# A change to a kernel

A Trainium2 kernel in raw Bass. Each change is traced through the code before it is run; then its result is given, and at the end why.

## The kernel

This version passes the check below. Parts that the changes do not touch are left out, as marked.

~~~python
from contextlib import ExitStack
import concourse.bass as bass
from concourse import mybir
P = 128
F32 = mybir.dt.float32
F16 = mybir.dt.float16
I32 = mybir.dt.int32
U32 = mybir.dt.uint32
ALU = mybir.AluOpType
ACT = mybir.ActivationFunctionType
AX_X = mybir.AxisListType.X
NEG = -3.0e38
LN_EPS = 1e-5
ROUND = 12582912.0
W_SCALE = 256.0
A_SCALE = 16.0
class Chain:
    def __init__(self, engine, sem):
        self.engine, self.sem, self.n = engine, sem, 0
    def restart(self):
        self.engine.sem_clear(self.sem)
        self.n = 0
# ... lines 23 to 26 left out
def build(nc, x, ctx, g_xattn, g_ffn, wq, wk, gamma_raw, gate_w, w1, w3, w2, sw1, sw3, sw2,
          fgate_w, fup_w, fdown_w, out):
    B, S, D = x.shape
    C = ctx.shape[2]
    E, _, I = w1.shape
    T = B * S
    TT = T // P
    R = S // P
    KD = D // P
    TOPK = int(S * 0.3)
    KI = (I + P - 1) // P
    I_LAST = I - (KI - 1) * P
    SLOTS = 2 * TT + E
    E2 = 2
    stack = ExitStack()
    with stack:
        def sb(name, shape, dt=F32):
            return stack.enter_context(nc.sbuf_tensor(name, shape, dt))
        def sem(name):
            return stack.enter_context(nc.semaphore(name))
        PS = stack.enter_context(nc.psum_tensor("PS", [P, 8, 512], F32))
        bank = [PS[:, i, :] for i in range(8)]
        X = sb("X", [P, TT, D])
        BIG = sb("BIG", [P, 34816])
        WORK = sb("WORK", [P, 9728])
        ident = sb("ident", [P, P])
# ... lines 53 to 57 left out
        def carve(region, name, at, shape, dt=F32):
            n = 1
            for s in shape[1:]:
                n *= s
            size = n * (2 if dt == F16 else 4)
            words = (size + 3) // 4
            assert at % 4 == 0 and at // 4 + words <= region.shape[1], (name, at, size)
            v = region[0:shape[0], at // 4:at // 4 + words]
            if dt != F32:
                v = v.bitcast(dt)
            if len(shape) == 3:
                v = v.rearrange("p (a b) -> p a b", b=shape[2])
            elif len(shape) == 4:
                v = v.rearrange("p (a b c) -> p a b c", b=shape[2], c=shape[3])
            elif len(shape) == 5:
                v = v.rearrange("p (a b c d) -> p a b c d", b=shape[2], c=shape[3], d=shape[4])
            return v
# ... lines 75 to 81 left out
        pool_chain = sem("pool_chain")
# ... lines 83 to 90 left out
        sim = carve(WORK, "sim", 0, [P, R, S])
# ... lines 92 to 94 left out
        topw = carve(WORK, "topw", 20480, [P, S])
        sig = carve(WORK, "sig", 22528, [P, 2, S])
        wqk = carve(WORK, "wqk", 26624, [P, 2, P])
        wqkT = carve(WORK, "wqkT", 27648, [P, 2, P])
        AL = carve(WORK, "AL", 28672, [P, TT])
        BE = carve(WORK, "BE", 28736, [P, TT])
# ... lines 101 to 106 stand in the diff
        coef_ok = sem("coef_ok")
        qk_mm = sem("qk_mm")
        qk_sb = sem("qk_sb")
        sim_mm = sem("sim_mm")
        sim_sb = sem("sim_sb")
        sig_sb = sem("sig_sb")
        xmix = sem("xmix")
# ... lines 114 to 119 stand in the diff
            link(v.tensor_scalar(a, var, LN_EPS, None, ALU.add))
            link(v.tensor_scalar(y.bitcast(I32), a.bitcast(I32), -0.5, 1597463007.0, ALU.mult, ALU.add))
            for _ in range(4):
                link(v.tensor_tensor(b, y, y, ALU.mult))
# ... lines 124 to 135 left out
        W2 = BIG[:, E * W13N // 2:E * (W13N + W2N) // 2].bitcast(F16)
# ... lines 137 to 140 left out
        split_h = sem("split_h")
        split_l = sem("split_l")
        pad_ok = sem("pad_ok")
        CHUNKS = [(0, 0, 2), (0, 2, 2), (1, 0, 2), (1, 2, 2), (2, 0, 1), (2, 1, 1), (2, 2, 1)]
        NCH = len(CHUNKS)
# ... lines 146 to 166 left out
        def load_slot(sp, n, src):
            for j in range(NCH):
                sp.wait_ge(split_l, n * NCH + (1 + max(j - NBUF + 1, 0)))
                sp.dma_start(chunk_stage(j), chunk_src(j, src)).then_inc(stage_in[j % NBUF], 16)
        def split_hi(act, n, slot):
            for j in range(NCH):
                act.wait_ge(stage_in[j % NBUF], n * (16 * PER_BUF[j % NBUF]) + 16 * (j // NBUF + 1))
                nc.scalar.activation(chunk_stage(j), chunk_stage(j), ACT.Copy, scale=W_SCALE).then_inc(split_s, 1)
                act.wait_ge(split_s, n * NCH + (j + 1))
                nc.scalar.activation(chunk_dst(j, slot, 0), chunk_stage(j), ACT.Copy).then_inc(split_h, 1)
        def split_lo(pool, n, slot):
            for j in range(NCH):
                pool.wait_ge(split_h, n * NCH + (j + 1))
                nc.gpsimd.tensor_tensor(chunk_dst(j, slot, 1), chunk_stage(j), chunk_dst(j, slot, 0),
                                        ALU.subtract).then_inc(split_l, 1)
        def expert_src(e):
            return w1[e, :, :], w3[e, :, :], w2[e, :, :]
        def shared_src(h):
            return sw1[:, h * I:(h + 1) * I], sw3[:, h * I:(h + 1) * I], sw2[h * I:(h + 1) * I, :]
        def a_sync(sp):
            sp.dma_start(wqk[:, 0, :], wq).then_inc(wqk_in, 16)
            sp.dma_start(wqk[:, 1, :], wk).then_inc(wqk_in, 16)
            sp.dma_start(ctx_tok, ctx_rows).then_inc(ctx_in, 16)
# ... lines 190 to 201 stand in the diff
            link(nc.gpsimd.memset(ident[:, :], 0.0))
# ... lines 203 to 210 stand in the diff
            link(nc.scalar.activation(GATES[:, 0:4], GATES[:, 0:4], ACT.Tanh))
            nc.scalar.activation(GATES[:, 4:5], GATES[:, 4:5], ACT.Sigmoid).then_inc(gates_ok, 1)
            for c in range(4):
                act.wait_ge(ctxT_mm, c + 1)
# ... lines 215 to 243 stand in the diff
            for c in range(4):
                for j in range(4):
                    ins = nc.tensor.transpose(bank[c][:, j * P:(j + 1) * P], ctx_tok[:, c * 4 + j, :], ident[:, :])
                ins.then_inc(ctxT_mm, 1)
            pe.wait_ge(wqk_in, 32)
            for j in range(2):
# ... lines 250 to 271 stand in the diff
            dve.wait_ge(gates_ok, 1)
            link(v.tensor_tensor(GATES[:, 6:7], GATES[:, 0:1], GATES[:, 4:5], ALU.mult))
            link(v.tensor_tensor(GATES[:, 5:6], GATES[:, 0:1], GATES[:, 6:7], ALU.subtract))
            link(v.tensor_scalar(GATES[:, 6:7], GATES[:, 6:7], 0.5, None, ALU.mult))
# ... lines 276 to 303 stand in the diff
        hid = carve(WORK, "hid", 11264, [P, 2, KI * P])
        hT = carve(WORK, "hT", 14336, [P, 2, 2, KI * P], F16)
        yo = carve(WORK, "yo", 17408, [P, 2, D])
# ... lines 307 to 329 left out
        ONES = sb("ONES", [P, P], F16)
        IOTA = sb("IOTA", [P, SLOTS])
# ... lines 332 to 338 left out
        const_ok = sem("const_ok")
# ... lines 340 to 378 left out
        SH, MO = Unit("sh"), Unit("mo")
# ... lines 380 to 419 left out
        def dve_hid(dve, q, up, u):
            dve.wait_ge(q.sil_ok, u + 1)
            nc.vector.scalar_tensor_tensor(hid[:, up, 0:I], bank[3 + up][:, 0:I], A_SCALE / W_SCALE, sil[:, up, :],
                                           ALU.mult, ALU.mult).then_inc(q.hid_ok, 1)
        def dve_thl(dve, q, up, u):
            dve.wait_ge(q.th_hi, u + 1)
            nc.vector.tensor_tensor(hT[:, up, 1, :], bank[5][:, 0:KI * P], hT[:, up, 0, :], ALU.subtract).then_inc(q.th_lo, 1)
        def b_constants(pool, link):
# ... lines 428 to 431 left out
            link(g.memset(ONES[:, :], 1.0))
            link(g.iota(IOTAI, pattern=[[1, SLOTS]], base=0, channel_multiplier=0))
# ... lines 434 to 444 stand in the diff
            with sp.Fori(0, TT // 2) as j:
# ... lines 446 to 454 stand in the diff
            sp.dma_start(slotmap, map_dram.rearrange("(s p) o -> s (p o)", p=P)).then_inc(map_in, 16)
            for p in range(2):
                sp.nop().then_inc(yst[p], 16)
            with sp.Fori(0, SLOTS // 2) as j:
                for p in range(2):
# ... lines 460 to 467 stand in the diff
                for k in range(2):
                    nc.gpsimd.indirect_dma_start(map_dram, bass.IndirectOffsetOnAxis(ap=POS[:, k, t:t + 1], axis=0),
                                                 TOK[:, t:t + 1], None).then_inc(map_done, 16)
            pool.wait_ge(idx_ok, 1)
            def fetch(j, p, first):
# ... lines 473 to 475 left out
                nc.gpsimd.tensor_copy(idx1[:, p:p + 1], IDX[:, bass.ds(j * 2 + p, 1)]).then_inc(idx1_ok, 1)
# ... lines 477 to 496 left out
        def b_scalar(act):
# ... lines 498 to 515 left out
            act_thi(act, SH, 1, 2 * TT - 3)
            act_sil(act, SH, 0, 2 * TT - 2)
# ... lines 518 to 525 stand in the diff
            act_hi(act, MO, 0, 0)
            def slot(j, p, first, last):
# ... lines 528 to 549 left out
        def b_tensor(pe):
            pe.wait_ge(x1_ok, TT)
            pe.wait_ge(gatew_in, 16)
            for k in range(KD):
                ins = nc.tensor.transpose(bank[7][:, k * E:(k + 1) * E], gatew[:, k * P:(k + 1) * P], ident[0:E, 0:E])
# ... lines 555 to 561 stand in the diff
                pe.wait_ge(SH.th_lo, u + 1)
                if h == 0:
                    pe.wait_ge(SH.y_out, t)
                ins = pe_y(SH, h, E - 2 + h, bank[6], h == 0, h == 1)
                if h == 1:
                    ins.then_inc(SH.y_mm, 1)
# ... lines 568 to 767 left out
        H = D // HD
        G = C // HD
        HG = H // G
# ... lines 771 to 786 left out
        SOFT_SCALE = 1.0 / float(HD) ** 0.5
# ... lines 788 to 794 left out
        t_mm = sem("t_mm")
        t_hi = sem("t_hi")
# ... lines 797 to 802 left out
        b_mm = sem("b_mm")
        exp_ok = sem("exp_ok")
        pv_mm = sem("pv_mm")
        o_sb = sem("o_sb")
        o_ok = sem("o_ok")
        x3_ok = sem("x3_ok")
# ... lines 809 to 828 left out
        def c_sync(sp):
# ... lines 830 to 842 left out
            def batch(b, last):
                if not last:
                    sp.wait_ge(v_ok, b * G + G)
                    load_ctx(b + 1)
                for g in range(G):
# ... lines 848 to 853 stand in the diff
                        sp.wait_ge(t_free, tuse(b, "q", R - 1) + 1)
                    for gg in {5: (0, 1, 2, 3), 6: (4, 5), 7: (6,)}[g]:
                        sp.wait_ge(b_mm, (b * G + gg + 1) * 2 * HG)
                        stack_group(b + 1, gg)
# ... lines 858 to 872 stand in the diff
            pool.wait_ge(v_ones, 1)
            def values(b, g):
                nc.gpsimd.nop(nofuse=True)
# ... lines 876 to 884 left out
        def c_scalar(act):
# ... lines 886 to 901 left out
            def batch(b, last):
                for g in range(G):
                    for tp in range(2):
                        n = (b * G + g) * 2 + tp
                        for h in range(HG):
                            act.wait_ge(b_mm, n * HG + (h + 1))
                            nc.scalar.activation(PB[:, tp, 2 * h:2 * h + 2, :], BPAIR[h % 2], ACT.Exp,
                                                 scale=SOFT_SCALE).then_inc(exp_ok, 1)
                            if tp == 0 and h == 3 and not (last and g == G - 1):
                                maxima(b, g, (g + 1) % 2)
                            if tp == 1 and h == 0 and g > 0:
                                out_copy(b, g - 1)
                            if tp == 1 and h == 3 and not last:
                                if g == 1:
                                    hi_ctx(b)
                                if 1 <= g <= R:
                                    hi_q(b, g - 1)
                out_copy(b, G - 1)
# ... lines 920 to 928 left out
        def c_tensor(pe):
# ... lines 930 to 983 left out
            def batch(b, last, first=False):
# ... lines 985 to 1027 left out
        def c_vector(dve):
# ... lines 1029 to 1043 left out
            def lo(b, kind, i, dst, src, hi):
# ... lines 1045 to 1075 left out
            def batch(b, last):
                for g in range(G):
                    u = b * G + g
                    for tp in range(2):
                        ahead = not (last and g >= G - 2)
                        for h in range(HG):
                            if ahead:
                                max_slot(u + 2, g, tp, h)
                            if tp == 0 and h == 1 and not last and 1 <= g <= R:
                                norm(b + 1, g - 1)
                            if tp == 1 and h == 2 and g > 0:
                                out_add(b, g - 1)
                            if tp == 1 and h == 3 and not last:
                                if g == 1:
                                    lo_ctx(b)
                                if 1 <= g <= R:
                                    lo_q(b, g - 1)
                out_add(b, G - 1)
# ... lines 1094 to 1107 left out
            dve.wait_ge(o_ok, B * G)
            v.nop().then_inc(x3_ok, 1)
        v_ones = sem("v_ones")
        oo_ok = sem("oo_ok")
        F = fgate_w.shape[0]
        QB = 32
        NB = D // QB
        FT = F // P
        FCH = F // D
        TINY = 1e-30
# ... lines 1118 to 1141 stand in the diff
                self.q_ok = sem(f"{name}_q_ok")
                self.up_ok = sem(f"{name}_up_ok")
                self.n_ok = sem(f"{name}_n_ok")
                self.dq_ok = sem(f"{name}_dq_ok")
                self.t_mm = sem(f"{name}_t_mm")
                self.t_hi = sem(f"{name}_t_hi")
                self.t_lo = sem(f"{name}_t_lo")
        QW, QX, QH = Quant("qw"), Quant("qx"), Quant("qh")
# ... lines 1150 to 1159 left out
        def scales(link, src, sc, n, back):
            v = nc.vector
            link(v.tensor_reduce(sc[:, 0, :], blocks(src), AX_X, ALU.max, apply_absolute_value=True))
            link(v.tensor_scalar(sc[:, 0, :], sc[:, 0, :], 1.0 / 448.0, TINY, ALU.mult, ALU.max))
            link(v.tensor_scalar(sc[:, 2, :], sc[:, 0, :], -back, None, ALU.mult))
            return v.reciprocal(sc[:, 1, :], sc[:, 0, :])
        def round_e4m3(link, q, e):
            v = nc.vector
            link(v.tensor_scalar(e.bitcast(I32), e.bitcast(I32), 0x7F800000, 0x00400000, ALU.bitwise_and, ALU.bitwise_or))
            link(v.scalar_tensor_tensor(q, e, LEAST, q, ALU.max, ALU.add))
            return v.scalar_tensor_tensor(q, e, LEAST, q, ALU.max, ALU.subtract)
        def pool_q(pool, s, n, x, sc, nb):
            pool.wait_ge(s.inv_ok, n)
            nc.gpsimd.tensor_tensor(blocks(x), blocks(x), spread(sc[:, 1, :], nb), ALU.mult).then_inc(s.q_ok, 1)
        def pool_dq(pool, s, n, x, sc, nb):
            pool.wait_ge(s.n_ok, n)
            nc.gpsimd.tensor_tensor(blocks(x), blocks(x), spread(sc[:, 2, :], nb), ALU.mult).then_inc(s.dq_ok, 1)
# ... lines 1177 to 1213 stand in the diff
            def quant_h(n, p):
                pool_q(pool, QH, n + 1, hq[:, p, :], hsc, F // QB)
                pool_dq(pool, QH, n + 1, hq[:, p, :], hsc, F // QB)
# ... lines 1217 to 1220 left out
                    quant_h(j * 2 + p, p)
            quant_x(TT - 1, 1)
# ... lines 1223 to 1238 stand in the diff
                nc.scalar.activation(fxT[:, p, 0, :], bank[7], ACT.Copy).then_inc(QX.t_hi, 1)
            def gates(n):
                for c in range(FCH):
                    act.wait_ge(gu_mm, n * FCH + (c + 1))
                    nc.scalar.activation(sg[:, c % 2, :], bank[2 * (c % 2)], ACT.Silu, scale=FSCALE).then_inc(sg_ok, 1)
            def quant_h(n, p):
                for c in range(FCH):
                    act.wait_ge(QH.t_mm, n * FCH + (c + 1))
                    nc.scalar.activation(fhT[:, 0, 4 * c:4 * c + 4, :], bank[4 + c % 2].rearrange("p (k f) -> p k f", k=4),
                                         ACT.Copy).then_inc(QH.t_hi, 1)
# ... lines 1249 to 1257 left out
            with act.Fori(0, TT // 2 - 1) as j:
                for p in range(2):
# ... lines 1260 to 1263 left out
                    act_up(act, QH, n + 1, hq[:, 1 - p, :], he)
            gates(TT - 1)
            quant_h(TT - 2, 0)
# ... lines 1267 to 1284 stand in the diff
                    ins = nc.tensor.transpose(bank[7][:, k * P:(k + 1) * P], fx[:, p, k * P:(k + 1) * P], ident[:, :])
                ins.then_inc(QX.t_mm, 1)
            def gates(n, p, first):
                pe.wait_ge(QX.t_lo, n + 1)
                for c in range(FCH):
                    if not (first and c < 2):
                        pe.wait_ge(h_ok, n * FCH + (c - 1))
                    for w, b in ((GW, 2 * (c % 2)), (UW, 2 * (c % 2) + 1)):
                        i = 0
# ... lines 1294 to 1300 stand in the diff
                pe.wait_ge(QH.dq_ok, n + 1)
                for c in range(FCH):
                    if c >= 2:
                        pe.wait_ge(QH.t_lo, n * FCH + (c - 1))
# ... lines 1305 to 1307 left out
                    ins.then_inc(QH.t_mm, 1)
                pe.wait_ge(x4_ok, n + 1)
                i = 0
                for k in range(FT):
# ... lines 1312 to 1324 stand in the diff
                    gates(n, 1 - p, False)
# ... lines 1326 to 1330 left out
        def d_vector(dve):
# ... lines 1332 to 1357 stand in the diff
                dve.wait_ge(fxn_ok, n + 1)
                scales(link, fx[:, p, :], xsc, NB, A_SCALE).then_inc(QX.inv_ok, 1)
            def x_second(n, p):
                dve.wait_ge(QX.up_ok, n + 1)
                round_e4m3(link, fx[:, p, :], fe).then_inc(QX.n_ok, 1)
            def x_third(n, p):
                dve.wait_ge(QX.t_hi, n + 1)
                v.tensor_tensor(fxT[:, p, 1, :], bank[7], fxT[:, p, 0, :], ALU.subtract).then_inc(QX.t_lo, 1)
            def hidden(n, p, c):
                dve.wait_ge(sg_ok, n * FCH + (c + 1))
# ... lines 1368 to 1380 left out
            def add(n):
# ... lines 1382 to 1418 left out
        def end_sync(sp):
# ... lines 1420 to 1422 left out
            sp.wait_ge(out_done, 16 * B)
        @block.sync
        def _(sp):
# ... lines 1426 to 1432 stand in the diff
            a_gpsimd(pool)
# ... lines 1434 to 1478 left out
~~~

## The check

Each version is built for the chip and then run in the instruction-level simulator with its race detector on. The run must end, and the outputs must be finite and agree with the reference within bounds. A version can fail by a data race, a semaphore race, a deadlock, NaN or inf, wrong values, a read of memory that it has not written, or a refusal by the build. The simulator fills memory that was never written with NaN and refuses most reads of bytes that still belong to an earlier tile. The race detector takes semaphore waits and drains, with what follows from them, as order. Queue order serves between TensorE's matmuls and transposes, except in the row-tile case below; on another engine it does not order a compute instruction's write after an earlier compute instruction's read, whatever the distance. It also counts as data races, when nothing orders them, two engines on one PSUM bank and 32-partition quadrant, reads included; two matmuls from different row tiles of one tiling mode into one bank and quadrant; and two Pool instructions in which different Q7 cores both read or both write the same 16 partitions, the cores being counted from each operand's start partition. A wait on an engine's compute instruction covers its earlier compute instructions. Most reads of SBUF or PSUM bytes last written under another tensor's name are refused, padding included.

## Change 1, to the kernel above

~~~diff
--- before.py
+++ after.py
@@ -101,6 +101,17 @@
         top8 = carve(WORK, "top8", 28800, [P, 8])
         th = carve(WORK, "th", 28832, [P, R])
         bnst = carve(WORK, "bnst", 28864, [P, 6])
+        srow = [carve(WORK, f"srow{i}", 37632 + i * 4 * R, [P, R]) for i in range(9)]
+        th_try, spread_, step, gain, count0, count1, diff, outside, rank = srow
+        smv = carve(WORK, "smv", 37632 + 36 * R, [P, R, 2])
+        top16 = carve(WORK, "top16", 37632 + 44 * R, [P, R, 2 * 8])
+        pick = carve(WORK, "pick", 37632 + 108 * R, [P, R, 2 * 8])
+        missed = carve(WORK, "missed", 37632 + 172 * R, [P, R], F16)
+        misses = carve(WORK, "misses", 37632 + 174 * R, [P, 1])
+        missed_any = carve(WORK, "missed_any", 37632 + 175 * R, [P, 1], I32)
+        WINDOW = 2 * 8
+        AIM = TOPK - (WINDOW + 1) / 2.0
+        TRIES = 3
         SIM_SCALE = 1.0 / (float(C // 4) ** 0.5 * 4)
         ctxT_mm = sem("ctxT_mm")
         ctxT_sb = sem("ctxT_sb")
@@ -114,6 +125,8 @@
         adj_ok = sem("adj_ok")
         adjT_mm = sem("adjT_mm")
         x1_ok = sem("x1_ok")
+        missed_ok = sem("missed_ok")
+        missed_mm = sem("missed_mm")
         def rsqrt(link, var, y, n):
             a, b = NEWT[:, 0, 0:n], NEWT[:, 1, 0:n]
             v = nc.vector
@@ -190,12 +203,30 @@
             sp.dma_start(GATES[:, 0:2], g_xattn.rearrange("(a n) -> a n", a=1).to_broadcast([P, 2])).then_inc(gates_in, 16)
             sp.dma_start(GATES[:, 2:4], g_ffn.rearrange("(a n) -> a n", a=1).to_broadcast([P, 2])).then_inc(gates_in, 16)
             sp.dma_start(GATES[:, 4:5], gamma_raw.rearrange("(a n) -> a n", a=1).to_broadcast([P, 1])).then_inc(gates_in, 16)
+            for p in range(2):
+                w_load(sp, 0, p)
             for b in range(B):
                 sp.dma_start(X[:, b * R:(b + 1) * R, :], x_rows[:, b * R:(b + 1) * R, :]).then_inc(x_in[b], 16)
-            with sp.Fori(0, E - 2) as e:
-                load_slot(sp, e, (w1[e, :, :], w3[e, :, :], w2[e, :, :]))
+            for p in range(2):
+                w_store(sp, 0, p)
+            with sp.Fori(0, 2) as b:
+                for c in (2, 3):
+                    w_load(sp, b, c)
+                for c in (4, 5):
+                    w_load(sp, b, c)
+                for c in (2, 3):
+                    w_store(sp, b, c)
+                for i in range(2):
+                    load_slot(sp, b * 2 + i, expert_src(b * 2 + i))
+                for c in (4, 5):
+                    w_store(sp, b, c)
+            for c in (2, 3):
+                w_load(sp, 2, c)
+            load_slot(sp, 4, expert_src(4))
+            for c in (2, 3):
+                w_store(sp, 2, c)
             for h in range(2):
-                load_slot(sp, E - 2 + h, shared_src(h))
+                load_slot(sp, 5 + h, shared_src(h))
         def a_gpsimd(pool):
             link = Chain(pool, pool_chain)
             nc.gpsimd.nop().then_inc(split_l, 1)
@@ -203,8 +234,21 @@
             nc.gpsimd.affine_select(out=ident[:, :], in_=ident[:, :], compare_op=ALU.not_equal, fill=1.0,
                                     base=0, pattern=[[-1, P]], channel_multiplier=1).then_inc(ident_ok, 1)
             b_constants(pool, link)
-            with pool.Fori(0, E) as e:
-                split_lo(pool, e, e)
+            w_pool(pool, 0, 0)
+            with pool.Fori(0, 2) as b:
+                w_pool(pool, b, 2)
+                w_pool(pool, b, 4)
+                for i in range(2):
+                    split_lo(pool, b * 2 + i, b * 2 + i)
+            w_pool(pool, 2, 2)
+            split_lo(pool, 4, 4)
+            for p in range(2):
+                pool.wait_ge(fw_st[p], 16 * NW // 2)
+            pool.wait_ge(split_l, 5 * NCH + 1)
+            pads(link, range(5, E))
+            nc.gpsimd.nop().then_inc(pad_ok, 1)
+            for h in range(2):
+                split_lo(pool, 5 + h, E - 2 + h)
         def a_scalar(act):
             link = Chain(act, act_chain)
             act.wait_ge(gates_in, 48)
@@ -215,29 +259,46 @@
                 nc.scalar.activation(ctxT[:, c * 512:(c + 1) * 512], bank[c][:, :], ACT.Copy).then_inc(ctxT_sb, 1)
             act.wait_ge(ctxT_mm, 5)
             nc.scalar.activation(wqkT.rearrange("p a b -> p (a b)"), bank[4][:, 0:2 * P], ACT.Copy).then_inc(ctxT_sb, 1)
-            act.wait_ge(coef_ok, 1)
-            def batch(b):
-                link.restart()
+            def head(b, first):
                 for i, (dst, src) in enumerate(((qT, bank[2]), (kT, bank[3]))):
                     act.wait_ge(qk_mm, b * 2 + (i + 1))
                     nc.scalar.activation(dst, src[:, :], ACT.Copy).then_inc(qk_sb, 1)
                 for r in range(R):
+                    act.wait_ge(sim_mm, b * R + (r + 1))
+                    nc.scalar.activation(sim[:, r, :], bank[4 + r][:, :], ACT.Copy).then_inc(sim_sb, 1)
+                if first:
+                    act.wait_ge(coef_ok, 1)
+                for r in range(R):
                     xt = X[:, b * R + r, :]
                     nc.scalar.activation(xt, xt, ACT.Identity, scale=AL[:, bass.ds(b * R + r, 1)],
                                          bias=BE[:, bass.ds(b * R + r, 1)]).then_inc(xmix, 1)
+            def sigmoids(b):
+                act.wait_ge(sim_sb, b * R + R)
                 for r in range(R):
-                    act.wait_ge(sim_mm, b * R + (r + 1))
-                    nc.scalar.activation(sim[:, r, :], bank[4 + r][:, :], ACT.Copy).then_inc(sim_sb, 1)
                     if r >= 2:
                         act.wait_ge(adj_ok, b * R + (r - 1))
-                    nc.scalar.activation(sig[:, r % 2, :], bank[4 + r][:, :], ACT.Sigmoid, scale=SIM_SCALE).then_inc(sig_sb, 1)
-            with act.Fori(0, B - 1) as b:
-                batch(b)
+                    nc.scalar.activation(sig[:, r % 2, :], sim[:, r, :], ACT.Sigmoid, scale=SIM_SCALE).then_inc(sig_sb, 1)
+            w_act_up(act, 0, 0)
+            head(0, True)
+            w_act_hi(act, 0, 0, True)
+            with act.Fori(0, 2) as b:
+                sigmoids(b)
+                head(b + 1, False)
+                for c in (2, 4):
+                    w_act_up(act, b, c)
+                    w_act_hi(act, b, c, False)
                 for i in range(2):
                     split_hi(act, b * 2 + i, b * 2 + i)
-            batch(B - 1)
-            for i in range(2):
-                split_hi(act, 2 * (B - 1) + i, 2 * (B - 1) + i)
+            sigmoids(2)
+            head(3, False)
+            w_act_up(act, 2, 2)
+            w_act_hi(act, 2, 2, False)
+            split_hi(act, 4, 4)
+            sigmoids(3)
+            for p in range(2):
+                act.wait_ge(fw_st[p], 16 * NW // 2)
+            for h in range(2):
+                split_hi(act, 5 + h, E - 2 + h)
         def a_tensor(pe):
             pe.wait_ge(ident_ok, 1)
             pe.wait_ge(ctx_in, 16)
@@ -250,22 +311,39 @@
                 ins = nc.tensor.transpose(bank[4][:, j * P:(j + 1) * P], wqk[:, j, :], ident[:, :])
             ins.then_inc(ctxT_mm, 1)
             pe.wait_ge(ctxT_sb, 5)
-            with pe.Fori(0, B) as b:
+            def head(b):
                 for i in range(2):
                     nc.tensor.matmul(bank[2 + i][:, :], wqkT[:, i, :], ctxT[:, bass.ds(b * S, S)],
                                      start=True, stop=True).then_inc(qk_mm, 1)
                 pe.wait_ge(qk_sb, b * 2 + 2)
                 for r in range(R):
                     nc.tensor.matmul(bank[4 + r][:, :], qT[:, r * P:(r + 1) * P], kT, start=True, stop=True).then_inc(sim_mm, 1)
+            def rest(b):
+                pe.wait_ge(missed_ok, b + 1)
+                nc.tensor.matmul(bank[0][:, 0:R], ONES[:, :], missed, start=True, stop=True).then_inc(missed_mm, 1)
                 pe.wait_ge(adj_ok, b * R + R)
                 for r in range(R):
                     for c in range(R):
                         ins = nc.tensor.transpose(bank[r][:, c * P:(c + 1) * P], sim[:, c, r * P:(r + 1) * P], ident[:, :])
                     ins.then_inc(adjT_mm, 1)
+            head(0)
+            w_transpose(pe, 0, 0, True)
+            pe.wait_ge(const_ok, 1)
+            with pe.Fori(0, 2) as b:
+                rest(b)
                 pe.wait_ge(x1_ok, b * R + R)
+                head(b + 1)
+                for c in (2, 4):
+                    w_transpose(pe, b, c, False)
+            rest(2)
+            pe.wait_ge(x1_ok, 3 * R)
+            head(3)
+            w_transpose(pe, 2, 2, False)
+            rest(3)
         def a_vector(dve):
             link = Chain(dve, dve_chain)
             v = nc.vector
+            w_scales(dve, link, 0, 0)
             for b in range(B):
                 dve.wait_ge(x_in[b], 16)
             stats(link, range(TT), bnst)
@@ -276,28 +354,103 @@
             link(v.tensor_scalar(AL, RSTD[:, :], GATES[:, 5:6], None, ALU.mult))
             link(v.scalar_tensor_tensor(BE, AL, -1.0, MV[:, :, 0], ALU.mult, ALU.mult))
             v.tensor_scalar(AL, AL, 1.0, None, ALU.add).then_inc(coef_ok, 1)
-            with dve.Fori(0, B) as b:
+            w_round(dve, link, 0, 0)
+            dve.wait_ge(const_ok, 1)
+            def search(b):
+                link.restart()
+                dve.wait_ge(sim_sb, b * R + R)
+                v.nop(nofuse=True)
+                for r in range(R):
+                    link(v.bn_stats(bnst, sim[:, r, :]))
+                    link(v.bn_aggr(smv[:, r, :], bnst))
+                link(v.tensor_scalar(spread_.bitcast(I32), smv[:, :, 1].bitcast(I32), 0.5, 532487669.0, ALU.mult, ALU.add))
+                link(v.scalar_tensor_tensor(th_try, spread_, 0.52, smv[:, :, 0], ALU.mult, ALU.add))
+                link(v.tensor_scalar(gain, spread_, 1.0 / (0.36 * S), None, ALU.mult))
+                for n in range(TRIES):
+                    count, last = (count0, count1) if n % 2 == 0 else (count1, count0)
+                    for r in range(R):
+                        link(v.tensor_scalar(topw, sim[:, r, :], th_try[:, r:r + 1], None, ALU.is_ge, ALU.add,
+                                             accum_out=count[:, r:r + 1]))
+                    if n:
+                        link(v.tensor_tensor(diff, count, last, ALU.subtract))
+                        link(v.scalar_tensor_tensor(diff, diff, -1.0, diff, ALU.mult, ALU.max))
+                        link(v.tensor_scalar(diff, diff, 1.0, None, ALU.max))
+                        link(v.reciprocal(diff, diff))
+                        link(v.scalar_tensor_tensor(step, step, -1.0, step, ALU.mult, ALU.max))
+                        link(v.tensor_tensor(gain, step, diff, ALU.mult))
+                    link(v.tensor_scalar(outside, count, -AIM, None, ALU.add))
+                    link(v.tensor_tensor(step, outside, gain, ALU.mult))
+                    link(v.tensor_tensor(outside, outside, outside, ALU.mult))
+                    link(v.tensor_scalar(outside, outside, WINDOW ** 2 / 4.0, None, ALU.is_gt))
+                    link(v.tensor_tensor(step, step, outside, ALU.mult))
+                    link(v.tensor_tensor(th_try, th_try, step, ALU.add))
+            def threshold(b):
                 link.restart()
                 for r in range(R):
-                    dve.wait_ge(sim_sb, b * R + (r + 1))
-                    v.nop(nofuse=True)
-                    src = sim[:, r, :]
-                    for n in range((TOPK - 1) // 8):
-                        link(v.max(top8, src))
-                        link(v.match_replace(topw, top8, src, NEG))
-                        src = topw
-                    link(v.max(top8, src))
-                    k = (TOPK - 1) % 8
+                    link(v.tensor_scalar(topw, sim[:, r, :], th_try[:, r:r + 1], None, ALU.is_ge, ALU.add,
+                                         accum_out=rank[:, r:r + 1]))
+                    link(v.scalar_tensor_tensor(topw, topw, NEG, sim[:, r, :], ALU.mult, ALU.add))
+                    link(v.max(top16[:, r, 0:8], topw))
+                    link(v.match_replace(topw, top16[:, r, 0:8], topw, NEG))
+                    link(v.max(top16[:, r, 8:16], topw))
+                link(v.tensor_scalar(rank, rank, -1.0, TOPK - 1.0, ALU.mult, ALU.add))
+                link(v.tensor_scalar(outside, rank, (1.0 - WINDOW) / 2.0, None, ALU.add))
+                link(v.tensor_tensor(outside, outside, outside, ALU.mult))
+                v.tensor_scalar(missed, outside, WINDOW ** 2 / 4.0, None, ALU.is_gt).then_inc(missed_ok, 1)
+                link(v.tensor_tensor(pick, IOTA[:, 0:WINDOW].unsqueeze(1).to_broadcast([P, R, WINDOW]),
+                                     rank.unsqueeze(2).to_broadcast([P, R, WINDOW]), ALU.is_equal))
+                link(v.tensor_tensor(pick, pick, top16, ALU.mult))
+                link(v.tensor_reduce(th, pick, AX_X, ALU.add))
+                dve.wait_ge(missed_mm, b + 1)
+                v.nop(nofuse=True)
+                link(v.tensor_reduce(misses, bank[0][:, 0:R], AX_X, ALU.add))
+                link(v.tensor_copy(missed_any, misses))
+                some = dve.value_load(missed_any[0:1, 0:1], min_val=0, max_val=P * R)
+                with dve.If(some > 0):
+                    for r in range(R):
+                        link.restart()
+                        link(v.tensor_copy(topw, sim[:, r, :]))
+                        with dve.Fori(0, (TOPK - 1) // 8):
+                            link.restart()
+                            link(v.max(top8, topw))
+                            link(v.match_replace(topw, top8, topw, NEG))
+                        link.restart()
+                        link(v.max(top8, topw))
+                        k = (TOPK - 1) % 8
+                        link(v.tensor_copy(th[:, r:r + 1], top8[:, k:k + 1]))
+                link.restart()
+            def mix(b):
+                for r in range(R):
                     dve.wait_ge(sig_sb, b * R + (r + 1))
-                    v.scalar_tensor_tensor(sim[:, r, :], sim[:, r, :], top8[:, k:k + 1], sig[:, r % 2, :],
+                    v.scalar_tensor_tensor(sim[:, r, :], sim[:, r, :], th[:, r:r + 1], sig[:, r % 2, :],
                                            ALU.is_ge, ALU.mult).then_inc(adj_ok, 1)
-                    dve.wait_ge(adj_ok, b * R + (r + 1))
+                dve.wait_ge(adj_ok, b * R + R)
                 for r in range(R):
                     xt = X[:, b * R + r, :]
                     dve.wait_ge(xmix, b * R + (r + 1))
                     link(v.scalar_tensor_tensor(xt, sim[:, r, :], GATES[:, 6:7], xt, ALU.mult, ALU.add))
                     dve.wait_ge(adjT_mm, b * R + (r + 1))
                     v.scalar_tensor_tensor(xt, bank[r][:, :], GATES[:, 6:7], xt, ALU.mult, ALU.add).then_inc(x1_ok, 1)
+            with dve.Fori(0, 2) as b:
+                search(b)
+                w_low(dve, b, 0)
+                threshold(b)
+                mix(b)
+                w_scales(dve, link, b, 2)
+                w_round(dve, link, b, 2)
+                w_scales(dve, link, b, 4)
+                w_low(dve, b, 2)
+                w_round(dve, link, b, 4)
+            search(2)
+            w_low(dve, 2, 0)
+            threshold(2)
+            mix(2)
+            w_scales(dve, link, 2, 2)
+            w_round(dve, link, 2, 2)
+            search(3)
+            w_low(dve, 2, 2)
+            threshold(3)
+            mix(3)
         xn = carve(WORK, "xn", 0, [P, 2, D])
         xT = carve(WORK, "xT", 4096, [P, 2, 2, KD * P], F16)
         sil = carve(WORK, "sil", 8192, [P, 2, I])
@@ -434,11 +587,13 @@
             link(g.iota(TOKI, pattern=[[P, TT]], base=0, channel_multiplier=1))
             link(g.tensor_copy(IOTA[:, :], IOTAI))
             link(g.tensor_copy(TOK[:, :], TOKI))
-            for s in range(E):
+            pads(link, range(5))
+            g.nop().then_inc(const_ok, 1)
+        def pads(link, slots):
+            for s in slots:
                 for lo in range(2):
                     at = s * W2N + lo * (W2N // 2) + (KI - 1) * D
-                    link(g.memset(W2[I_LAST:P, at:at + D], 0.0))
-            g.nop().then_inc(const_ok, 1)
+                    link(nc.gpsimd.memset(W2[I_LAST:P, at:at + D], 0.0))
         def b_sync(sp):
             sp.wait_ge(x1_ok, TT)
             sp.dma_start(gatew, gate_w).then_inc(gatew_in, 16)
@@ -446,9 +601,10 @@
                 for p in range(2):
                     sp.wait_ge(SH.x_ok, j * 2 + (p + 1))
                     sp.dma_start(xn_dram[bass.ds(j * (2 * P) + p * P, P), :], xn[:, p, :]).then_inc(xn_st[p], 16)
-            sp.wait_ge(SH.y_mm, TT)
-            for i in range(2):
-                load_slot(sp, E + i, expert_src(E - 2 + i))
+            for i in range(3):
+                if i == 1:
+                    sp.wait_ge(SH.y_mm, TT)
+                load_slot(sp, 7 + i, expert_src(5 + i))
             sp.wait_ge(map_zero, 1)
             sp.dma_start(map_dram.rearrange("(s p) o -> s (p o)", p=P), slotmap).then_inc(map_init, 16)
             sp.wait_ge(map_done, 16 * 2 * TT)
@@ -460,8 +616,8 @@
                     sp.wait_ge(MO.y_out, j * 2 + (p + 2))
                     sp.dma_start(y_dram[bass.ds(j * (2 * P) + p * P, P), :], yo[:, p, :]).then_inc(yst[p], 16)
         def b_gpsimd(pool):
-            for i in range(2):
-                split_lo(pool, E + i, E - 2 + i)
+            for i in range(3):
+                split_lo(pool, 7 + i, 5 + i)
             pool.wait_ge(map_init, 16)
             pool.wait_ge(pos_ok, 1)
             for t in range(TT):
@@ -518,8 +674,8 @@
             act_thi(act, SH, 0, 2 * TT - 2)
             act_sil(act, SH, 1, 2 * TT - 1)
             act_thi(act, SH, 1, 2 * TT - 1)
-            for i in range(2):
-                split_hi(act, E + i, E - 2 + i)
+            for i in range(3):
+                split_hi(act, 7 + i, 5 + i)
             nc.scalar.nop().then_inc(MO.y_out, 1)
             act.wait_ge(d12_ok, 1)
             nc.scalar.activation(CW[:, :, 1], CW[:, :, 0], ACT.Exp).then_inc(e12_ok, 1)
@@ -555,7 +711,8 @@
             ins.then_inc(gw_mm, 1)
             pe.wait_ge(gw_ok, 1)
             pe.wait_ge(const_ok, 1)
-            pe.wait_ge(split_l, E * NCH + 1)
+            pe.wait_ge(split_l, 7 * NCH + 1)
+            pe.wait_ge(pad_ok, 1)
             pe.wait_ge(SH.x_ok, 1)
             pe_tx(SH, 0, 0)
             def finish(j, u, h, t):
@@ -848,6 +1005,10 @@
                     u = b * G + g
                     if not (last and g == G - 1):
                         maxima(u + 1, (g + 1) % G, (g + 1) % 2)
+                    if last and g in (2, 4, 6):
+                        sp.wait_ge(b_mm, u * 2 * HG)
+                    if last and g in (2, 4, 6):
+                        load_weights(UW, 1, g // 2 - 1, uw_in)
                     if last or g < 5:
                         continue
                     if g == 5:
@@ -858,15 +1019,25 @@
                 if not last:
                     sp.wait_ge(b_mm, (b * G + G) * 2 * HG)
                     stack_group(b + 1, G - 1)
+            def load_weights(dst, m, j, loaded):
+                sp.dma_start(dst[:, j, :, :, :], wdq_dram[m * FCH + j, :, :].rearrange(
+                    "p (l k f) -> p l k f", l=2, k=KD)).then_inc(loaded, 16)
             load_ctx(0)
             sp.wait_ge(cpad_ok, 1)
             sp.wait_ge(t_free, tuse(None, "q", R - 1) + 1)
             for g in range(G):
                 stack_group(0, g)
             maxima(0, 0, 0)
+            for j in range(FCH):
+                load_weights(GW, 0, j, gw_in)
             with sp.Fori(0, B - 1) as b:
                 batch(b, False)
             batch(B - 1, True)
+            sp.wait_ge(b_mm, B * G * 2 * HG)
+            load_weights(UW, 1, FCH - 1, uw_in)
+            sp.wait_ge(pv_mm, B * G * 2)
+            for j in range(FCH):
+                load_weights(DW, 2, j, dw_in)
         def c_gpsimd(pool):
             pool.wait_ge(x2_ok, 1)
             nc.gpsimd.memset(V.rearrange("p a b c -> p (a b c)"), 1.0).then_inc(v_ones, 1)
@@ -1118,24 +1289,31 @@
         LEAST = 1.5 * 2.0 ** 14
         FSCALE = 1.0 / (W_SCALE * A_SCALE)
         NGRP = 4
-        GW = carve(BIG, "GW", 0, [P, KD, 2, F], F16)
-        UW = carve(BIG, "UW", 32768, [P, KD, 2, F], F16)
-        DW = carve(BIG, "DW", 65536, [P, FT, 2, D], F16)
-        hq = carve(BIG, "hq", 98304, [P, 2, F])
-        he = carve(BIG, "he", 114688, [P, F])
-        fhT = carve(BIG, "fhT", 122880, [P, 2, FT, P], F16)
-        fxT = carve(BIG, "fxT", 131072, [P, 2, 2, D], F16)
+        GW = carve(BIG, "GW", 106496, [P, FCH, 2, KD * D], F16)
+        UW = carve(BIG, "UW", 0, [P, FCH, 2, KD * D], F16)
+        DW = carve(BIG, "DW", 32768, [P, FCH, 2, KD * D], F16)
+        GW, UW, DW = (a.rearrange("p c l (k f) -> p c l k f", k=KD) for a in (GW, UW, DW))
+        hq = carve(BIG, "hq", 65536, [P, 2, F])
+        he = carve(BIG, "he", 81920, [P, F])
+        fhT = carve(BIG, "fhT", 90112, [P, 2, FT, P], F16)
+        fxT = carve(BIG, "fxT", 98304, [P, 2, 2, D], F16)
         fx = carve(WORK, "fx", 0, [P, 2, D])
         fe = carve(WORK, "fe", 4096, [P, D])
         sg = carve(WORK, "sg", 6144, [P, 2, D])
         hsc = carve(WORK, "hsc", 10240, [P, 3, F // QB])
         xsc = carve(WORK, "xsc", 11008, [P, 3, NB])
         bnst_d = carve(WORK, "bnst_d", 11200, [P, 6])
-        wst = carve(WORK, "wst", 11264, [P, 2, NGRP, D])
-        we = carve(WORK, "we", 27648, [P, NGRP, D])
-        wsc = carve(WORK, "wsc", 35840, [P, NGRP, 3, NB])
+        wst = carve(BIG, "wst", 56320, [P, 2, NGRP, D])
+        we = carve(BIG, "we", 72704, [P, 2, NGRP * D])
+        wo = carve(BIG, "wo", 120832, [P, 2, 2, NGRP * D], F16)
+        wsc = carve(BIG, "wsc", 137216, [P, 2, 3, NGRP * NB])
+        NW = 3 * FCH
+        wdq_dram = nc.dram_tensor("wdq_scratch", [NW, P, 2 * NGRP * D], F16, kind="Internal").ap()
         fw_in = [sem("fw_in0"), sem("fw_in1")]
-        wq_chain = sem("wq_chain")
+        fw_st = [sem("fw_st0"), sem("fw_st1")]
+        gw_in = sem("gw_in")
+        uw_in = sem("uw_in")
+        dw_in = sem("dw_in")
         class Quant:
             def __init__(self, name):
                 self.inv_ok = sem(f"{name}_inv_ok")
@@ -1177,37 +1355,69 @@
         def act_up(act, s, n, x, e):
             act.wait_ge(s.q_ok, n)
             nc.scalar.activation(e, x, ACT.Copy, scale=2.0 ** 20).then_inc(s.up_ok, 1)
-        GROUPS = FT // NGRP
-        def wgroups(each):
-            return [(0, 0), (1, GROUPS), (2, 2 * GROUPS)]
-        def w_src(m, j, i):
+        def w_which(b, c):
+            if c < 2:
+                assert isinstance(b, int) and b == 0
+                return c, 0
+            return (c - 2, b + 1) if c < 4 else (2, b * 2 + (c - 4))
+        def w_load(sp, b, c):
+            m, j = w_which(b, c)
+            if c >= 2:
+                sp.wait_ge(QW.t_mm, b * 4 + (c - 1))
             if m < 2:
-                a = (fgate_w, fup_w)[m]
-                return a[bass.ds(j * (NGRP * P) + i * P, P), :]
-            return fdown_w[bass.ds(j * P, P), i * D:(i + 1) * D]
-        def w_dst(m, j, i, lo):
-            if m < 2:
-                return (GW, UW)[m][:, :, lo, bass.ds(j * (NGRP * P) + i * P, P)]
-            return DW[:, i * 4:(i + 1) * 4, lo, bass.ds(j * P, P)]
-        def d_sync(sp):
-            sp.wait_ge(x3_ok, 1)
-            for m, n0 in wgroups(0):
-                with sp.Fori(0, GROUPS // 2) as jj:
-                    for p in range(2):
-                        n = jj * 2 + (n0 + p)
-                        sp.wait_ge(QW.t_mm, (jj * 2 + n0) * NGRP + (1 + ((p - 1) * NGRP if n0 else 0)))
-                        for i in range(NGRP):
-                            sp.dma_start(wst[:, p, i, :], w_src(m, jj * 2 + p, i)).then_inc(fw_in[p], 16)
+                src = (fgate_w, fup_w)[m].rearrange("(j i p) k -> p j i k", i=NGRP, p=P)
+            else:
+                src = fdown_w.rearrange("(i p) (j k) -> p j i k", p=P, k=D)
+            sp.dma_start(wst[:, c % 2, :, :].unsqueeze(1), src[:, bass.ds(j, 1), :, :]).then_inc(fw_in[c % 2], 16)
+        def w_store(sp, b, c):
+            m, j = w_which(b, c)
+            sp.wait_ge(QW.t_lo, b * 4 + (c + 1))
+            sp.dma_start(wdq_dram[bass.ds(j + m * FCH, 1), :, :].rearrange("o p f -> (o p) f"),
+                         wo[:, c % 2, :, :].rearrange("p l f -> p (l f)")).then_inc(fw_st[c % 2], 16)
+        def w_flat(p):
+            return wst[:, p, :, :].rearrange("p i k -> p (i k)")
+        def w_pool(pool, b, c):
+            for p in range(2):
+                pool_q(pool, QW, b * 4 + (c + p + 1), w_flat(p), wsc[:, p], NGRP * NB)
+            for p in range(2):
+                pool_dq(pool, QW, b * 4 + (c + p + 1), w_flat(p), wsc[:, p], NGRP * NB)
+        def w_act_up(act, b, c):
+            for p in range(2):
+                act_up(act, QW, b * 4 + (c + p + 1), w_flat(p), we[:, p, :])
+        def w_banks(p):
+            return PS[:, 4 * p:4 * p + 4, :].rearrange("p k f -> p (k f)")
+        def w_act_hi(act, b, c, first):
+            for p in range(2):
+                act.wait_ge(QW.t_mm, b * 4 + (c + p + 1))
+                if not first:
+                    act.wait_ge(fw_st[p], b * 32 + c // 2 * 16)
+                nc.scalar.activation(wo[:, p, 0, :], w_banks(p), ACT.Copy).then_inc(QW.t_hi, 1)
+        def w_transpose(pe, b, c, first):
+            for p in range(2):
+                if p == 1 and c < 4:
+                    pe.wait_ge(sim_sb, b * R + (R if first else 2 * R))
+                if c >= 4:
+                    pe.wait_ge(QW.t_lo, b * 4 + (c + p - 1))
+                pe.wait_ge(QW.dq_ok, b * 4 + (c + p + 1))
+                for i in range(NGRP):
+                    for k in range(KD):
+                        ins = nc.tensor.transpose(bank[4 * p + k][:, i * P:(i + 1) * P],
+                                                  wst[:, p, i, k * P:(k + 1) * P], ident[:, :])
+                ins.then_inc(QW.t_mm, 1)
+        def w_scales(dve, link, b, c):
+            for p in range(2):
+                dve.wait_ge(fw_in[p], b * 32 + (c // 2 + 1) * 16)
+                scales(link, w_flat(p), wsc[:, p], NGRP * NB, W_SCALE).then_inc(QW.inv_ok, 1)
+        def w_round(dve, link, b, c):
+            for p in range(2):
+                dve.wait_ge(QW.up_ok, b * 4 + (c + p + 1))
+                round_e4m3(link, w_flat(p), we[:, p, :]).then_inc(QW.n_ok, 1)
+        def w_low(dve, b, c):
+            for p in range(2):
+                dve.wait_ge(QW.t_hi, b * 4 + (c + p + 1))
+                nc.vector.tensor_tensor(wo[:, p, 1, :], w_banks(p), wo[:, p, 0, :], ALU.subtract).then_inc(QW.t_lo, 1)
         def d_gpsimd(pool):
             pool.wait_ge(x3_ok, 1)
-            for m, n0 in wgroups(0):
-                with pool.Fori(0, GROUPS // 2) as jj:
-                    for p in range(2):
-                        c = (jj * 2 + (n0 + p)) * NGRP
-                        for i in range(NGRP):
-                            pool_q(pool, QW, c + (i + 1), wst[:, p, i, :], wsc[:, i], NB)
-                        for i in range(NGRP):
-                            pool_dq(pool, QW, c + (i + 1), wst[:, p, i, :], wsc[:, i], NB)
             def quant_x(n, p):
                 pool_q(pool, QX, n + 1, fx[:, p, :], xsc, NB)
                 pool_dq(pool, QX, n + 1, fx[:, p, :], xsc, NB)
@@ -1223,16 +1433,6 @@
             quant_h(TT - 2, 0)
             quant_h(TT - 1, 1)
         def d_scalar(act):
-            for m, n0 in wgroups(0):
-                with act.Fori(0, GROUPS // 2) as jj:
-                    for p in range(2):
-                        c = (jj * 2 + (n0 + p)) * NGRP
-                        for i in range(NGRP):
-                            act_up(act, QW, c + (i + 1), wst[:, p, i, :], we[:, i, :])
-                        for i in range(NGRP):
-                            act.wait_ge(QW.t_mm, c + (i + 2))
-                            nc.scalar.activation(w_dst(m, jj * 2 + p, i, 0),
-                                                 bank[i].rearrange("p (k f) -> p k f", k=4), ACT.Copy).then_inc(QW.t_hi, 1)
             def quant_x(n, p):
                 act_up(act, QX, n + 1, fx[:, p, :], fe)
                 act.wait_ge(QX.t_mm, n + 1)
@@ -1267,18 +1467,6 @@
             act_up(act, QH, TT, hq[:, 1, :], he)
             quant_h(TT - 1, 1)
         def d_tensor(pe):
-            nc.tensor.nop().then_inc(QW.t_mm, 1)
-            for m, n0 in wgroups(0):
-                with pe.Fori(0, GROUPS // 2) as jj:
-                    for p in range(2):
-                        c = (jj * 2 + (n0 + p)) * NGRP
-                        pe.wait_ge(QW.t_lo, c + 1)
-                        for i in range(NGRP):
-                            pe.wait_ge(QW.dq_ok, c + (i + 1))
-                            for k in range(4):
-                                ins = nc.tensor.transpose(bank[i][:, k * P:(k + 1) * P],
-                                                          wst[:, p, i, k * P:(k + 1) * P], ident[:, :])
-                            ins.then_inc(QW.t_mm, 1)
             def t_x(n, p):
                 pe.wait_ge(QX.dq_ok, n + 1)
                 for k in range(KD):
@@ -1294,7 +1482,7 @@
                         for k in range(KD):
                             for a, l in ((0, 0), (0, 1), (1, 0)):
                                 ins = nc.tensor.matmul(bank[b], fxT[:, p, a, k * P:(k + 1) * P],
-                                                       w[:, k, l, c * D:(c + 1) * D], start=(i == 0), stop=(i == 3 * KD - 1))
+                                                       w[:, c, l, k, :], start=(i == 0), stop=(i == 3 * KD - 1))
                                 i += 1
                     ins.then_inc(gu_mm, 1)
             def down(n, p):
@@ -1312,13 +1500,15 @@
                     if k % 4 == 0:
                         pe.wait_ge(QH.t_lo, n * FCH + (k // 4 + 1))
                     for a, l in ((0, 0), (0, 1), (1, 0)):
-                        ins = nc.tensor.matmul(bank[6], fhT[:, a, k, :], DW[:, k, l, :], start=(i == 0), stop=(i == 3 * FT - 1))
+                        ins = nc.tensor.matmul(bank[6], fhT[:, a, k, :], DW[:, k // KD, l, k % KD, :], start=(i == 0), stop=(i == 3 * FT - 1))
                         i += 1
                 ins.then_inc(d_mm, 1)
-            pe.wait_ge(QW.t_lo, 3 * FT + 1)
             t_x(0, 0)
+            pe.wait_ge(gw_in, 16 * FCH)
+            pe.wait_ge(uw_in, 16 * FCH)
             gates(0, 0, True)
             t_x(1, 1)
+            pe.wait_ge(dw_in, 16 * FCH)
             with pe.Fori(0, TT // 2 - 1) as j:
                 for p in range(2):
                     n = j * 2 + (p + 1)
@@ -1332,26 +1522,9 @@
             link = Chain(dve, dve_chain)
             link.restart()
             v = nc.vector
-            v.nop().then_inc(QW.t_lo, 1)
             v.nop().then_inc(x4_ok, 1)
             stats(link, range(TT), bnst_d)
             link(v.tensor_scalar(GATES[:, 7:8], GATES[:, 3:4], FSCALE, None, ALU.mult))
-            for m, n0 in wgroups(0):
-                with dve.Fori(0, GROUPS // 2) as jj:
-                    link.restart()
-                    for p in range(2):
-                        n = jj * 2 + (n0 + p)
-                        c = n * NGRP
-                        dve.wait_ge(fw_in[p], (jj + n0 // 2) * (16 * NGRP) + 16 * NGRP)
-                        for i in range(NGRP):
-                            scales(link, wst[:, p, i, :], wsc[:, i], NB, W_SCALE).then_inc(QW.inv_ok, 1)
-                        for i in range(NGRP):
-                            dve.wait_ge(QW.up_ok, c + (i + 1))
-                            round_e4m3(link, wst[:, p, i, :], we[:, i, :]).then_inc(QW.n_ok, 1)
-                        for i in range(NGRP):
-                            dve.wait_ge(QW.t_hi, c + (i + 1))
-                            v.tensor_tensor(w_dst(m, jj * 2 + p, i, 1), bank[i].rearrange("p (k f) -> p k f", k=4),
-                                            w_dst(m, jj * 2 + p, i, 0), ALU.subtract).then_inc(QW.t_lo, 1)
             def x_first(n, p):
                 v.tensor_scalar(fx[:, p, :], X[:, n, :], MV[:, bass.ds(n, 1), 0], RSTD[:, bass.ds(n, 1)],
                                 ALU.subtract, ALU.mult).then_inc(fxn_ok, 1)
@@ -1426,7 +1599,6 @@
             a_sync(sp)
             b_sync(sp)
             c_sync(sp)
-            d_sync(sp)
             end_sync(sp)
         @block.gpsimd
         def _(pool):
~~~

### Trace

1. Hunks in order.
- WORK gains `srow`, `smv`, `top16`, `pick`, `missed`, `misses` and `missed_any` from byte 37632; new semaphores `missed_ok`, `missed_mm`.
- `a_sync`: FFN weight loads and stores are interleaved with expert slots; the shared halves become n=5,6.
- `a_gpsimd`: `w_pool`, late `pads`, `pad_ok`.
- `a_scalar`: `head`/`sigmoids`, the sigmoid now reading `sim`; the chain restart is gone.
- `a_tensor`: `head`, `rest`, a `missed` matmul on bank 0, `w_transpose` on banks 0-7.
- `a_vector`: search, windowed top-16, an `If` fallback, `mix`.
- Phase B: three late experts, n=7..9.
- Phase C sync: `load_weights`.
- Phase D: BIG layout, `wdq_scratch`, `fw_st`, `gw_in`, `uw_in`, `dw_in`; the quantising loops and `d_sync` go.

2. Sizes. The carves and B loops give R=4, B=4, KD=4, D=512, F=2048, FCH=4, NW=12. WORK scratch ends at 37632+176·4=38336, limit 38912. In BIG (139264 bytes): `wst` 56320-72704, `we` to 89088, `wo` 120832-137216, `wsc` to 138752. In phase D: UW 0-32768, DW to 65536, `hq` to 81920, `he` to 90112, `fhT` to 98304, `fxT` to 102400, GW 106496-139264. All fit without overlap.

3. Do five expert slots overlap the staging? W13N's line is not printed. If I=352 (I_LAST=96) with hi and lo halves, five W13 slots end at 56320, W2 starts at 90112, and five W2 slots end at 120832. The first and the last are exactly the carve edges of `wst` and `wo`, and `we` ends at 89088, below W2's start, so the layout is consistent. Slots 5 to 7 do overlap staging. ACT and Pool both execute `wait_ge(fw_st[p], 16 * NW // 2)`, 96, which is six stores per parity. A store waits on `t_lo`, behind `t_hi`, `t_mm` and `dq_ok`, so every staging reader is finished.

4. Tile numbering n=b·4+c+p: 0,1; b=0: 2..5; b=1: 6..9; b=2: 10,11. That is twelve. `w_which` gives gate/up j=0 then 1..3, and down j=0..3. Load n waits `t_mm` ≥ n-1, the transpose of n-2; for n=2 that is 1. `fw_in` for n=6 is 32+32=64, the fourth load of parity 0. `w_act_hi` for n=10 waits 64+16=80, five earlier stores. Store n waits `t_lo` ≥ n+1. All agree.

5. Can this pipeline deadlock? At b=0 Sync holds load 4 until `t_mm`≥3. PE transposes tile 2 after `x1_ok` 4, `head(1)` and `dq_ok` 3. DVE has issued `w_round` for 2,3 before waiting on load 4. Load 5 needs tile 3, which waits `sim_sb` 8, supplied by ACT's `head(1)` ahead of its weight work. ACT's hi of tile 2 waits `fw_st[0]`≥16; store 0 waits `t_lo` 1 from `w_low(dve, 0, 0)`, earlier. Tile 4 waits `t_lo` 3, which DVE gives before `w_round` of 4. Stores 4,5 wait `w_low` at b=1, after `search(1)`, whose `sim_sb` 8 already exists. The slot loads before those stores need ACT's `split_hi`, which follows hi of 4,5, and Pool's `split_lo`, which follows both `w_pool` calls. At the tail, stores 10,11 need `w_low(dve, 2, 2)`, fed by ACT before `split_hi(act, 4, 4)`. `sigmoids(3)` precedes the `fw_st` wait. No cycle is found.

6. PSUM. Is bank 0 free for the `missed` matmul? Tile 0, or tile 4 of the previous trip, was read by `w_low(dve, b, 0)` before `missed_ok`, and ACT's read precedes `t_hi`. `head(b+1)` writes banks 2 to 7 only after `x1_ok`, hence after both of those reads. Tile p=0 takes banks 0-3 after the `qk_sb` wait; p=1 takes banks 4-7 after `sim_sb`. `w_transpose` of 4 and 5 waits the corresponding low. The final `rest(3)` follows `w_low(dve, 2, 2)` through `missed_ok`. The Trainium skill's PSUM page makes bank-sharing engines a collision; each bank change here carries a semaphore.

7. `sim` and `sig`. ACT overwrites `sim` for b+1 after `sim_mm`, which follows `x1_ok` and so the adjacency transposes and DVE reads. The sigmoid reads `sim[:, r, :]` before DVE overwrites it, held by `sig_sb`. `sig` slots at r=2,3 wait `adj_ok`; r=0,1 of the next batch come after `x1_ok`.

8. Search arithmetic. TOPK=153, AIM=144.5; counts 137..152 lie within 8 of AIM. Rank = 152-count, 15..0. `missed` tests (rank-7.5)² > 64: rank 0 or 15 gives 56.25, rank -1 or 16 gives 72.25. `topw * NEG + sim` leaves elements below the trial intact, so `top16` index rank is the 153rd largest. `pick` multiplies finite values by 0 or 1, so the selected one survives the sum. IOTA and ONES are covered by `const_ok` waits on DVE and PE.

9. The fallback. DVE waits `missed_mm`, sums bank 0, converts to I32 through `link`, then `value_load`s. ONES makes every partition hold the total. In the branch 19 passes remove 152 and k=0 takes the 153rd. Restarts surround the `Fori`, and a restart follows the `If`, so chain counts agree on either path.

10. Same-engine DVE hazards. The Vector page says the drain does not make read-after-write safe. Results in search and threshold pass through `link`, except `missed`, consumed through `missed_ok`. Next-trip overwrites of `missed` follow `missed_mm`. Reuse of `wsc` and `we` returns through `fw_in` and `q_ok`.

11. Slots: `split_l` counts n=0..9; PE's `7 * NCH + 1` covers the shared halves, and `pad_ok` the late pads. Expert n=7 goes to slot 5, unused by SH; n=8,9 load after `SH.y_mm`. No other use of `pad_ok` is printed. The ACT chain now ends phase A unreset at its tanh increment; whether unseen ACT code begins a chain without restart cannot be read.

12. Layout of quantised weights. Bank k column i·P+f holds source row i·P+f transposed, so `wo` is (k f). GW is read as `w[:, c, l, k, :]`, DW as `DW[:, k // KD, l, k % KD, :]`; both match. The PE waits 64 on `gw_in`, `uw_in` and `dw_in`, the full sums of four DMAs each. The stores completed before `split_l` increments that Sync awaited, which orders DRAM.

13. Phase C overlap: UW quarter j is written after 2(j+1) groups' `b_mm`, the last after all; DW after all `pv_mm`. Phase C carves are left out. If eight stack groups of 4096 bytes stand at 0, two groups equal one 8192-byte quarter; the sizes are consistent but not proved. GW needs the region above 106496 free throughout phase C, also unseen.

14. Removed blocks: the seed nops of `QW.t_mm` and `QW.t_lo` go together with every wait counting them; `wq_chain` has no printed user left. No fault is found. The riskiest new access is the early GW/UW load into BIG, closed for UW by `sp.wait_ge(b_mm, u * 2 * HG)` subject to the unseen carves. The forecast is a pass, with a data race as the residual risk.

Verdict before the run: it passes the check (chance of passing: 74 in 100).

### Result

The version passed the check.

## Why change 1 passed

A near version failed with a data race:

~~~text
RaceCondition: Serialization hazard (Pool instruction with Q7 core 6 writing SBUF partitions 96-111 then Pool instruction with Q7 core 0 writing SBUF partitions 96-111): the earlier instruction is Pool instruction #82 and engine Pool is only synchronized with Pool instructions through #80 when the current instruction issues; two Q7 cores both reading, or both writing, the same 16 SBUF partitions at the same time can corrupt data and hang the Pool engine (seen on trn2 hardware). Make the Pool engine wait for the earlier instruction's completion before it issues the current one.
Earlier instruction:
[cut]
~~~

From that version to this one:

~~~diff
--- before.py
+++ after.py
@@ -245,4 +245,5 @@
             for p in range(2):
                 pool.wait_ge(fw_st[p], 16 * NW // 2)
+            pool.wait_ge(split_l, 5 * NCH + 1)
             pads(link, range(5, E))
             nc.gpsimd.nop().then_inc(pad_ok, 1)
~~~

The rule comes from the check and the message: two Pool instructions in which different Q7 cores write the same 16 partitions need a completion wait or an explicit drain between them. Program order is not enough; the Trainium skill's GPSIMD page likewise says consecutive Pool instructions are no barrier between cores.

The weak place is the late `pads(link, range(5, E))`. Its memset writes `W2[I_LAST:P, ...]`. The message's partitions 96-111 under core 0 fit a start at 96. Just before it stands `split_lo(pool, 4, 4)`, whose full-height subtractions, where they start at partition 0, put 96-111 on core 6. The two write different slots, yet share those partitions.

The `fw_st` waits cover `w_pool`, through the stores, but not the last of slot 4's subtractions. `pool.wait_ge(split_l, 5 * NCH + 1)` does: one nop plus 35 increments, 36 in all. The near version lacks exactly that line, and its message reports core 6 then core 0 writing 96-111, with Pool synchronized only through #80 and the earlier instruction #82. That #82 is a slot-4 `split_lo` is likely; the message does not name it.

In the kernel before the change all pads ran inside `b_constants`, ahead of every `split_lo`, so no pad memset followed a subtraction.

On a chip. No chip run of this version is shown, and a pass in the simulator leaves that open.

The trace in hindsight. The forecast was right, but the deciding wait was never tested. Step 3 closed the late work with the `fw_st` wait alone and step 11 mentioned the late pads only for `pad_ok`; no step set `split_lo(pool, 4, 4)` beside the memset or counted Q7 cores. Step 14 named the GW/UW load as riskiest instead.



Steps 3 and 13 rested on unprinted sizes and phase C carves, step 11 on whether unprinted lines use the ACT chain or `pad_ok`. The pass settles these for the simulator: no overlap, race or stall was reported there. Step 14's residual data race is not in the passing version.

To carry over. When a Pool write that starts at a nonzero partition is moved behind full-height Pool work, recount the Q7 cores from each operand's start partition and look for a wait or an explicit drain that covers the earlier Pool instruction's completion, even if the bytes differ.
